# Moving the query scaling to GpSimd and reordering the chunk's value and state matmuls around it

A Trainium2 kernel in raw Bass, reviewed for correctness before it was run.

## The reference

~~~python
import numpy as np
import jax
import jax.numpy as jnp
def _softmax(x, axis=-1):
    return jax.nn.softmax(x, axis=axis)
def _gelu(x):
    return jax.nn.gelu(x, approximate=True)
def _silu(x):
    return jax.nn.silu(x)
def _sigmoid(x):
    return jax.nn.sigmoid(x)
def _layernorm(x, axis=-1, eps=1e-05):
    m = jnp.mean(x, axis=axis, keepdims=True)
    v = jnp.var(x, axis=axis, keepdims=True)
    return (x - m) / jnp.sqrt(v + eps)
def _scatter_add(tgt, idx, src, axis=0):
    return tgt.at[idx].add(src)
def _segment_sum(src, seg, n):
    return jax.ops.segment_sum(src, seg, n)
kernel_name = 'mk_macaron_d1_jaxref_r8_018005'
def setup_inputs(seed: int=0):
    np.random.seed(seed)
    _w = jnp.asarray
    def _L0_attn_setup():
        import jax, jax.numpy as jnp
        import numpy as np
        B, S, D = (8, 128, 128)
        H, HD = (8, 64)
        HID = H * HD
        P = 2 * D
        K = 4
        EPS = 1e-06
        CAP = 15.0
        def _layernorm(x, g, b):
            mu = jnp.mean(x, -1, keepdims=True)
            var = jnp.var(x, -1, keepdims=True)
            return (x - mu) * jax.lax.rsqrt(var + EPS) * g + b
        def _soft_cap(v):
            return CAP * jnp.tanh(v / CAP)
        def _causal_conv_feat(x, w, b):
            L = x.shape[-1]
            xp = jnp.pad(x, ((0, 0), (0, 0), (K - 1, 0)))
            out = b
            for m in range(K):
                out = out + w[m] * xp[..., m:m + L]
            return out
        def _forward(x, ln_g, ln_b, mh_g, mh_b, W_up_l, b_up_l, W_up_r, b_up_r, W_down, b_down, conv_w, conv_b, W_skip, b_skip, W_i, b_i, W_f, b_f, W_o, b_o, W_q, b_q, W_k, b_k, W_v, b_v):
            Bs, Sl, _ = x.shape
            xn = _layernorm(x, ln_g, ln_b)
            x_t = xn @ W_up_l.T + b_up_l
            r_t = xn @ W_up_r.T + b_up_r
            x_c = jax.nn.silu(_causal_conv_feat(x_t, conv_w, conv_b))
            x_skip = x_c @ W_skip.T + b_skip
            q = (x_c @ W_q.T + b_q).reshape(Bs, Sl, H, HD)
            k = (x_c @ W_k.T + b_k).reshape(Bs, Sl, H, HD) / float(np.sqrt(HD))
            v = (x_t @ W_v.T + b_v).reshape(Bs, Sl, H, HD)
            i_pre = _soft_cap(x_c @ W_i.T + b_i)
            f_pre = _soft_cap(x_c @ W_f.T + b_f)
            o = jax.nn.sigmoid(x_t @ W_o.T + b_o)
            def step(carry, inp):
                c, n, m = carry
                qt, kt, vt, it, ft = inp
                m_t = jnp.maximum(ft + m, it)
                ie = jnp.exp(it - m_t)
                fe = jnp.exp(ft - m_t + m)
                c = fe[:, :, None, None] * c + ie[:, :, None, None] * jnp.einsum('bhd,bhe->bhde', vt, kt)
                n = fe[:, :, None] * n + ie[:, :, None] * kt
                num = jnp.einsum('bhde,bhe->bhd', c, qt)
                den = jnp.maximum(jnp.sum(n * qt, -1, keepdims=True), 1.0)
                return ((c, n, m_t), num / den)
            c0 = jnp.zeros((Bs, H, HD, HD), x.dtype)
            n0 = jnp.ones((Bs, H, HD), x.dtype)
            m0 = jnp.zeros((Bs, H), x.dtype)
            seq = tuple((jnp.moveaxis(a, 1, 0) for a in (q, k, v, i_pre, f_pre)))
            _, hs = jax.lax.scan(step, (c0, n0, m0), seq)
            h = o * jnp.moveaxis(hs, 0, 1).reshape(Bs, Sl, HID)
            hn = _layernorm(h.reshape(Bs, Sl, H, HD), mh_g, mh_b).reshape(Bs, Sl, HID)
            out = (hn + x_skip) * jax.nn.silu(r_t)
            return out @ W_down.T + b_down + x
        key = jax.random.key(seed)
        ks = jax.random.split(key, 16)
        def w(kk, shape):
            return jax.random.normal(kk, shape, jnp.float32) / np.sqrt(shape[-1]).astype(np.float32)
        return {'x': jax.random.normal(ks[0], (B, S, D), jnp.float32), 'ln_g': jnp.ones((D,), jnp.float32), 'ln_b': jnp.zeros((D,), jnp.float32), 'mh_g': jnp.ones((H, HD), jnp.float32), 'mh_b': jnp.zeros((H, HD), jnp.float32), 'W_up_l': w(ks[1], (P, D)), 'b_up_l': jnp.zeros((P,), jnp.float32), 'W_up_r': w(ks[2], (HID, D)), 'b_up_r': jnp.zeros((HID,), jnp.float32), 'W_down': w(ks[3], (D, HID)), 'b_down': jnp.zeros((D,), jnp.float32), 'conv_w': jax.random.normal(ks[4], (K,), jnp.float32) * 0.3, 'conv_b': jnp.zeros((), jnp.float32), 'W_skip': w(ks[5], (HID, P)), 'b_skip': jnp.zeros((HID,), jnp.float32), 'W_i': w(ks[6], (H, P)), 'b_i': jnp.zeros((H,), jnp.float32), 'W_f': w(ks[7], (H, P)), 'b_f': jnp.zeros((H,), jnp.float32), 'W_o': w(ks[8], (HID, P)), 'b_o': jnp.zeros((HID,), jnp.float32), 'W_q': w(ks[9], (HID, P)), 'b_q': jnp.zeros((HID,), jnp.float32), 'W_k': w(ks[10], (HID, P)), 'b_k': jnp.zeros((HID,), jnp.float32), 'W_v': w(ks[11], (HID, P)), 'b_v': jnp.zeros((HID,), jnp.float32)}
    _L0_attn_in = _L0_attn_setup()
    def _L0_ffn_setup():
        import jax, jax.numpy as jnp
        import numpy as np
        B, S, H, F, E = (2, 256, 128, 512, 8)
        key = jax.random.key(seed)
        ks = jax.random.split(key, 4)
        x = jax.random.normal(ks[0], (B, S, H), dtype=jnp.float32)
        w_router = jax.random.normal(ks[1], (H, E), dtype=jnp.float32) * 0.02
        w1 = jax.random.normal(ks[2], (E, H, F), dtype=jnp.float32) * 0.02
        b1 = jnp.zeros((E, F), dtype=jnp.float32)
        w2 = jax.random.normal(ks[3], (E, F, H), dtype=jnp.float32) * 0.02
        b2 = jnp.zeros((E, H), dtype=jnp.float32)
        return {'x': x, 'w_router': w_router, 'w1': w1, 'b1': b1, 'w2': w2, 'b2': b2}
    _L0_ffn_in = _L0_ffn_setup()
    _d = {'L0_attn_x': _L0_attn_in['x'], 'L0_attn_ln_g': _L0_attn_in['ln_g'], 'L0_attn_ln_b': _L0_attn_in['ln_b'], 'L0_attn_mh_g': _L0_attn_in['mh_g'], 'L0_attn_mh_b': _L0_attn_in['mh_b'], 'L0_attn_W_up_l': _L0_attn_in['W_up_l'], 'L0_attn_b_up_l': _L0_attn_in['b_up_l'], 'L0_attn_W_up_r': _L0_attn_in['W_up_r'], 'L0_attn_b_up_r': _L0_attn_in['b_up_r'], 'L0_attn_W_down': _L0_attn_in['W_down'], 'L0_attn_b_down': _L0_attn_in['b_down'], 'L0_attn_conv_w': _L0_attn_in['conv_w'], 'L0_attn_conv_b': _L0_attn_in['conv_b'], 'L0_attn_W_skip': _L0_attn_in['W_skip'], 'L0_attn_b_skip': _L0_attn_in['b_skip'], 'L0_attn_W_i': _L0_attn_in['W_i'], 'L0_attn_b_i': _L0_attn_in['b_i'], 'L0_attn_W_f': _L0_attn_in['W_f'], 'L0_attn_b_f': _L0_attn_in['b_f'], 'L0_attn_W_o': _L0_attn_in['W_o'], 'L0_attn_b_o': _L0_attn_in['b_o'], 'L0_attn_W_q': _L0_attn_in['W_q'], 'L0_attn_b_q': _L0_attn_in['b_q'], 'L0_attn_W_k': _L0_attn_in['W_k'], 'L0_attn_b_k': _L0_attn_in['b_k'], 'L0_attn_W_v': _L0_attn_in['W_v'], 'L0_attn_b_v': _L0_attn_in['b_v'], 'L0_ffn_w_router': _L0_ffn_in['w_router'], 'L0_ffn_w1': _L0_ffn_in['w1'], 'L0_ffn_b1': _L0_ffn_in['b1'], 'L0_ffn_w2': _L0_ffn_in['w2'], 'L0_ffn_b2': _L0_ffn_in['b2']}
    _x0 = _d['L0_attn_x']
    _d['L0_attn_x'] = jax.random.normal(jax.random.fold_in(jax.random.key(seed), 1), (4, 512, 128), dtype=_x0.dtype)
    del _x0
    return _d
def reference(L0_attn_x, L0_attn_ln_g, L0_attn_ln_b, L0_attn_mh_g, L0_attn_mh_b, L0_attn_W_up_l, L0_attn_b_up_l, L0_attn_W_up_r, L0_attn_b_up_r, L0_attn_W_down, L0_attn_b_down, L0_attn_conv_w, L0_attn_conv_b, L0_attn_W_skip, L0_attn_b_skip, L0_attn_W_i, L0_attn_b_i, L0_attn_W_f, L0_attn_b_f, L0_attn_W_o, L0_attn_b_o, L0_attn_W_q, L0_attn_b_q, L0_attn_W_k, L0_attn_b_k, L0_attn_W_v, L0_attn_b_v, L0_ffn_w_router, L0_ffn_w1, L0_ffn_b1, L0_ffn_w2, L0_ffn_b2):
    def _L0_attn_ref(x, ln_g, ln_b, mh_g, mh_b, W_up_l, b_up_l, W_up_r, b_up_r, W_down, b_down, conv_w, conv_b, W_skip, b_skip, W_i, b_i, W_f, b_f, W_o, b_o, W_q, b_q, W_k, b_k, W_v, b_v):
        import jax, jax.numpy as jnp
        import numpy as np
        B, S, D = (8, 128, 128)
        H, HD = (8, 64)
        HID = H * HD
        P = 2 * D
        K = 4
        EPS = 1e-06
        CAP = 15.0
        def _layernorm(x, g, b):
            mu = jnp.mean(x, -1, keepdims=True)
            var = jnp.var(x, -1, keepdims=True)
            return (x - mu) * jax.lax.rsqrt(var + EPS) * g + b
        def _soft_cap(v):
            return CAP * jnp.tanh(v / CAP)
        def _causal_conv_feat(x, w, b):
            L = x.shape[-1]
            xp = jnp.pad(x, ((0, 0), (0, 0), (K - 1, 0)))
            out = b
            for m in range(K):
                out = out + w[m] * xp[..., m:m + L]
            return out
        def _forward(x, ln_g, ln_b, mh_g, mh_b, W_up_l, b_up_l, W_up_r, b_up_r, W_down, b_down, conv_w, conv_b, W_skip, b_skip, W_i, b_i, W_f, b_f, W_o, b_o, W_q, b_q, W_k, b_k, W_v, b_v):
            Bs, Sl, _ = x.shape
            xn = _layernorm(x, ln_g, ln_b)
            x_t = xn @ W_up_l.T + b_up_l
            r_t = xn @ W_up_r.T + b_up_r
            x_c = jax.nn.silu(_causal_conv_feat(x_t, conv_w, conv_b))
            x_skip = x_c @ W_skip.T + b_skip
            q = (x_c @ W_q.T + b_q).reshape(Bs, Sl, H, HD)
            k = (x_c @ W_k.T + b_k).reshape(Bs, Sl, H, HD) / float(np.sqrt(HD))
            v = (x_t @ W_v.T + b_v).reshape(Bs, Sl, H, HD)
            i_pre = _soft_cap(x_c @ W_i.T + b_i)
            f_pre = _soft_cap(x_c @ W_f.T + b_f)
            o = jax.nn.sigmoid(x_t @ W_o.T + b_o)
            def step(carry, inp):
                c, n, m = carry
                qt, kt, vt, it, ft = inp
                m_t = jnp.maximum(ft + m, it)
                ie = jnp.exp(it - m_t)
                fe = jnp.exp(ft - m_t + m)
                c = fe[:, :, None, None] * c + ie[:, :, None, None] * jnp.einsum('bhd,bhe->bhde', vt, kt)
                n = fe[:, :, None] * n + ie[:, :, None] * kt
                num = jnp.einsum('bhde,bhe->bhd', c, qt)
                den = jnp.maximum(jnp.sum(n * qt, -1, keepdims=True), 1.0)
                return ((c, n, m_t), num / den)
            c0 = jnp.zeros((Bs, H, HD, HD), x.dtype)
            n0 = jnp.ones((Bs, H, HD), x.dtype)
            m0 = jnp.zeros((Bs, H), x.dtype)
            seq = tuple((jnp.moveaxis(a, 1, 0) for a in (q, k, v, i_pre, f_pre)))
            _, hs = jax.lax.scan(step, (c0, n0, m0), seq)
            h = o * jnp.moveaxis(hs, 0, 1).reshape(Bs, Sl, HID)
            hn = _layernorm(h.reshape(Bs, Sl, H, HD), mh_g, mh_b).reshape(Bs, Sl, HID)
            out = (hn + x_skip) * jax.nn.silu(r_t)
            return out @ W_down.T + b_down + x
        return _forward(x, ln_g, ln_b, mh_g, mh_b, W_up_l, b_up_l, W_up_r, b_up_r, W_down, b_down, conv_w, conv_b, W_skip, b_skip, W_i, b_i, W_f, b_f, W_o, b_o, W_q, b_q, W_k, b_k, W_v, b_v)
    def _L0_ffn_ref(x, w_router, w1, b1, w2, b2):
        import jax, jax.numpy as jnp
        import numpy as np
        B, S, H, F, E = (2, 256, 128, 512, 8)
        Bs, Ss, Hs = x.shape
        n_experts = w1.shape[0]
        logits = jnp.einsum('bsh,he->bse', x, w_router)
        probs = jax.nn.softmax(logits, axis=-1)
        sel = jnp.argmax(probs, axis=-1)
        wgt = jnp.take_along_axis(probs, sel[..., None], axis=-1)[..., 0]
        xt = x.reshape(-1, Hs)
        sel_t = sel.reshape(-1)
        wgt_t = wgt.reshape(-1)
        out = jnp.zeros_like(xt)
        for e in range(n_experts):
            h = jax.nn.relu(xt @ w1[e] + b1[e])
            y = h @ w2[e] + b2[e]
            m = (sel_t == e).astype(xt.dtype) * wgt_t
            out = out + m[:, None] * y
        return out.reshape(Bs, Ss, Hs)
    x = L0_attn_x
    x = x + 0.5 * _L0_ffn_ref(_layernorm(x, axis=-1), L0_ffn_w_router, L0_ffn_w1, L0_ffn_b1, L0_ffn_w2, L0_ffn_b2)
    x = x + _L0_attn_ref(_layernorm(x, axis=-1), L0_attn_ln_g, L0_attn_ln_b, L0_attn_mh_g, L0_attn_mh_b, L0_attn_W_up_l, L0_attn_b_up_l, L0_attn_W_up_r, L0_attn_b_up_r, L0_attn_W_down, L0_attn_b_down, L0_attn_conv_w, L0_attn_conv_b, L0_attn_W_skip, L0_attn_b_skip, L0_attn_W_i, L0_attn_b_i, L0_attn_W_f, L0_attn_b_f, L0_attn_W_o, L0_attn_b_o, L0_attn_W_q, L0_attn_b_q, L0_attn_W_k, L0_attn_b_k, L0_attn_W_v, L0_attn_b_v)
    x = x + 0.5 * _L0_ffn_ref(_layernorm(x, axis=-1), L0_ffn_w_router, L0_ffn_w1, L0_ffn_b1, L0_ffn_w2, L0_ffn_b2)
    return x
_drawn_inputs = setup_inputs
def setup_inputs(seed=0):
    import zlib
    import numpy as np
    out = dict(_drawn_inputs(seed))
    spreads = {'L0_attn_ln_g': (1.0, 0.2),
     'L0_attn_ln_b': (0.0, 0.1),
     'L0_attn_mh_g': (1.0, 0.2),
     'L0_attn_mh_b': (0.0, 0.1),
     'L0_attn_b_up_l': (0.0, 0.1),
     'L0_attn_b_up_r': (0.0, 0.1),
     'L0_attn_b_down': (0.0, 0.1),
     'L0_attn_b_skip': (0.0, 0.27),
     'L0_attn_b_i': (0.0, 0.8),
     'L0_attn_b_f': (0.0, 0.1),
     'L0_attn_b_o': (0.0, 0.715),
     'L0_attn_b_q': (0.0, 0.1),
     'L0_attn_b_k': (0.0, 0.1),
     'L0_attn_b_v': (0.0, 0.1),
     'L0_ffn_b1': (0.0, 0.8),
     'L0_ffn_b2': (0.0, 0.624)}
    factors = {'L0_ffn_w_router': 3.701, 'L0_ffn_w1': 7.197, 'L0_ffn_w2': 5.593}
    for name, (base, spread) in spreads.items():
        noise = np.random.default_rng([zlib.crc32(name.encode()), seed]).standard_normal(out[name].shape)
        drawn = base * np.exp(spread * noise) if base else spread * noise
        out[name] = jnp.asarray(drawn.astype(out[name].dtype))
    for name, factor in factors.items():
        out[name] = (out[name] * factor).astype(out[name].dtype)
    return out
~~~

## The kernel before

This version passed the check below.

Parts that the change does not touch are left out, as marked.

~~~python
import math
from contextlib import ExitStack
import concourse.bass as bass
from concourse import mybir
F32 = mybir.dt.float32
F32R = mybir.dt.float32r
BF16 = mybir.dt.bfloat16
I32 = mybir.dt.int32
U32 = mybir.dt.uint32
ALU = mybir.AluOpType
ACT = mybir.ActivationFunctionType
AX_X = mybir.AxisListType.X
P = 128
D = 128
NT = 16
NB = 4
NC = 4
S = NC * P
NE = 8
F = 512
FC = F // P
NBLK = NT + NE - 1
W1C = F + FC
SLOT = D + 1
SHARE = SLOT + D
SLOT1 = SHARE + 1
RING = 4
H = 8
HD = 64
HID = H * HD
NP_ = H // 2
EARLY = NT - 4
AHEAD = 5
AMID = 6
REGION = NT
NSLOT = NE * REGION + NBLK - AHEAD
FROWS = 4
CAP = 15.0
NEG = -1.0e30
CONST = {}
# ... lines 41 to 45 left out
NCONST = _at
FIRST, KEPT = CONST["mask"][0], CONST["sel"][0]
Q = P // NC
COPIES = Q // 8
COL = {"g": 0, "b": 1, "bshift": 2, "bul": 10, "bq": 12, "bk": 16, "bif": 20}
NCOL = 21
BROW = {"bv": 0, "bo": 512, "br": 1024, "bsk": 1536}
ROW = {"mhb": 0, "mhg": 512, "bdown": 1024, "cw": 1152, "cb": 1156}
NBROW, NROW = 2048, 1157
# ... lines 55 to 71 left out
def macaron(nc, x, consts, colpack, rowpack, w_router, w1, w2, b2, wul, wult, wurt, wqt, wkt, wskt, wvt, wot,
            wift, wdt, out):
    x_v = x.rearrange("(t p) d -> p t d", p=P)
    NFILL = -(-NSLOT // FROWS)
    slots = [nc.dram_tensor(f"slots_{f}", [n * P, w], F32, kind="Internal").ap()
             for f, (n, w) in enumerate(((NBLK, SLOT), (NFILL * FROWS, SLOT1)))]
    by_token = nc.dram_tensor("by_token", [NT * P + NBLK * P, D], F32, kind="Internal").ap()
    with ExitStack() as ctx:
        def sb(name, shape, dt=F32):
            return ctx.enter_context(nc.sbuf_tensor(name, shape, dt))
        def sem(name):
            return ctx.enter_context(nc.semaphore(name))
        bank = [ctx.enter_context(nc.psum_tensor(f"bank{i}", [P, 512], F32)) for i in range(8)]
        with ExitStack() as first:
            def whole(name, shape):
                return first.enter_context(nc.sbuf_tensor(name, shape, F32))
            W2 = whole("W2", [P, NE, FC, D])
            BROWS = whole("BROWS", [P, 4 * HID])
            WQT, WKT, WSKT = (whole(name, [P, 2, HID]) for name in ("WQT", "WKT", "WSKT"))
            whole("UNDER_WVL", [P, 2 * HID])
            WURT = whole("WURT", [P, HID])
            WCT = whole("WCT", [P, 256])
            whole("UNDER_XTL", [P, 512])
            XC = whole("XC", [P, 2, 512])
        with ExitStack() as second:
            second.enter_context(nc.sbuf_tensor("BEFORE_XN1", [P, NE * FC * D + 4 * HID], F32))
            XN1 = second.enter_context(nc.sbuf_tensor("XN1", [P, NT, SLOT1], F32))
        WQH, WKH, WSKH = (sb(name, [P, 2, HID], F32R) for name in ("WQH", "WKH", "WSKH"))
        XCH = sb("XCH", [P, 2, 512], F32R)
        WVH, WOH, WURH, XTH = (sb(name, [P, HID], F32R) for name in ("WVH", "WOH", "WURH", "XTH"))
        WQL, WKL, WSKL = (sb(name, [P, 2, HID], F32R) for name in ("WQL", "WKL", "WSKL"))
        WVL, WOL, WURL = (sb(name, [P, HID], F32R) for name in ("WVL", "WOL", "WURL"))
        WCL = sb("WCL", [P, 256], F32R)
        XTL, XCL = sb("XTL", [P, 512], F32R), sb("XCL", [P, 2, 512], F32R)
        X = sb("X", [P, NT, D])
        K = sb("K", [P, KEPT])
        COLS = sb("COLS", [P, NCOL])
        ROWS = sb("ROWS", [P, NROW])
        W1 = sb("W1", [P, NE, W1C])
        B2 = sb("B2", [P, NE, D])
        WR, WRC = sb("WR", [P, NE]), sb("WRC", [P, NE])
        TZ = sb("TZ", [P, D])
        FOLD = sb("FOLD", [P, 2, D])
        WULT = sb("WULT", [P, 3 + 256])
        WCH = sb("WCH", [P, 256], F32R)
        WIFT, WIF4 = sb("WIFT", [P, 2, 40]), sb("WIF4", [P, 2, 2, Q])
        WVT = sb("WVT", [P, 2, HID])
        WOT = sb("WOT", [P, 2, HID])
        WDT = sb("WDT", [P, FC, D])
        HBX = sb("HBX", [P, 2])
        BSH = sb("BSH", [P, 2, 4])
        IDB = sb("IDB", [P, P], BF16)
        MASKB = sb("MASKB", [P, 512], BF16)
        SKIPB = sb("SKIPB", [65, HID], F32R)
        SK23 = sb("SK23", [P, 2, HID])
        ONESR = sb("ONESR", [65, P], F32R)
        SELQ = sb("SELQ", [P, NC, H * P], BF16)
# ... lines 129 to 139 left out
        XN = [XN0, XN1]
        XNT = sb("XNT", [P, 4, 512])
        ST = sb("ST", [P, NT, 6])
        LNA = sb("LNA", [P, 8, NT])
        EX = sb("EX", [P, NT, NE])
        OH = sb("OH", [P, NT, NE])
        RT = sb("RT", [P, 8, NT])
        TOTE = sb("TOTE", [P, NE, NT])
        INCL = sb("INCL", [P, NE, NT])
        RK = sb("RK", [P, NT, NE])
        CMP = sb("CMP", [P, NE, NT])
        EB = sb("EB", [P, 8, NE])
        BE = sb("BE", [P, 24, NE])
        EIDF = sb("EIDF", [P, 24])
        EID, ROWNO = sb("EID", [P, 24], I32), sb("ROWNO", [P, 24], I32)
        FILL1 = sb("FILL1", [P, FROWS, SLOT])
        TRIB, ONESB, OHB = sb("TRIB", [P, P], BF16), sb("ONESB", [P, P], BF16), sb("OHB", [P, 4, NE], BF16)
        CT = sb("CT", [P, 16, NE])
        ROWF = sb("ROWF", [P, 24])
        POS = sb("POS", [P, NT], U32)
        MHALF = sb("MHALF", [P, NT])
        XB = sb("XB", [P, RING, SLOT])
        IDX = sb("IDX", [P, RING], U32)
        PB = sb("PB", [P, RING])
        XBT = sb("XBT", [P, 2, P])
        W1R = sb("W1R", [P, 2, W1C])
        HT = sb("HT", [P, 2, FC, P])
        YB = sb("YB", [P, RING, D])
        QKT = sb("QKT", [P, 8, 512])
        QT, KT = QKT[:, 0:4, :], QKT[:, 4:8, :]
        FILL = QKT[:, :, :].rearrange("p a n -> p (a n)")[:, 0:NBLK * SLOT].rearrange("p (k w) -> p k w", w=SLOT)
        YG = QT.rearrange("p a (t d) -> p (a t) d", d=D)
        ZB = sb("ZB", [P, 4, D])
        UB = sb("UB", [P, 4, D])
        SA = sb("SA", [P, 4, 6])
        LA = sb("LA", [P, 12, 4])
        YH = XNT[:, 0:2, :]
        TH = XNT[:, 2:4, :]
        TIF = sb("TIF", [P, 2, P])
        F15 = sb("F15", [P, P])
        FL = sb("FL", [P, 2, P])
        AG = sb("AG", [P, 2, P])
        MM = sb("MM", [P, P])
        REST = sb("REST", [P, P])
        MHI, MMID = sb("MHI", [P, P], BF16), sb("MMID", [P, P], BF16)
        M3 = sb("M3", [P, P], BF16)
        ENDS, CARRY = sb("ENDS", [P, 2, NC]), sb("CARRY", [P, 2, NC])
        MIN, MINC = sb("MIN", [P, NC + 1]), sb("MINC", [P, NC])
        PAIR = sb("PAIR", [P, 2])
        GM = sb("GM", [P, 2, NC * NP_])
        IO = sb("IO", [P, 192])
        WHERE = sb("WHERE", [P, 16])
        SELR, DECLQ, HEADS = (sb(name, [P, P]) for name in ("SELR", "DECLQ", "HEADS"))
        CMASK, ROWM, PICK = sb("CMASK", [P, NC]), sb("ROWM", [P, NC * NP_]), sb("PICK", [P, NC, H])
        NMU, BIF = sb("NMU", [P, 2]), sb("BIF", [P, 2])
        AC = sb("AC", [P, NC, H])
        EW = sb("EW", [P, NC, H])
        DEC = sb("DEC", [P, NC, NP_])
        MINB = sb("MINB", [P, NC, NP_])
        E1 = sb("E1", [P, NP_, P])
        QS = sb("QS", [P, NP_, P])
        KW = sb("KW", [P, 2, H, HD])
        VX = sb("VX", [P, 2, H, HD + 1])
        RTH = sb("RTH", [P, HID])
        xn_flat = XN0[:, :, :].rearrange("p t w -> p (t w)")
        OT = xn_flat[:, 0:2 * HID].rearrange("p (i n) -> p i n", i=2)
        GR23 = sb("GR23", [P, 2, HID])
        GR = [xn_flat[:, 2 * HID:3 * HID], xn_flat[:, 3 * HID:4 * HID], GR23[:, 0, :], GR23[:, 1, :]]
        XB1 = xn_flat[:, 2 * HID:2 * HID + RING * SLOT1].rearrange("p (j w) -> p j w", w=SLOT1)
        XBS = [XB, XB1]
        def x_at(f, t):
            return XN1[:, t, SLOT:SHARE] if f == 1 and t >= NT - 2 else X[:, t, :]
        SK = [HT[:, i, :, :].rearrange("p c t -> p (c t)") for i in range(2)] + [SK23[:, i, :] for i in range(2)]
        DT = WVT[:, :, :].rearrange("p i (m t) -> p i m t", t=P)
        PT = WOT[:, :, :].rearrange("p i (m t) -> p i m t", t=P)
        w1r_flat = W1R[:, :, :].rearrange("p i n -> p (i n)")
        H2 = w1r_flat[:, 0:HID].rearrange("p (h d) -> p h d", h=H)
        SQ = w1r_flat[:, HID:2 * HID].rearrange("p (h d) -> p h d", h=H)
        CS = sb("CS", [P, NP_, HD + 1])
        DN = sb("DN", [P, 2, 2, NP_])
        HS = sb("HS", [P, 4, H])
        OUT = sb("OUT", [P, HID])
        B2R = OUT[:, :].rearrange("p (j d) -> p j d", j=RING)
        OUTT = sb("OUTT", [P, FC, P])
        CREDIT = sb("CREDIT", [1, 13])
# ... lines 225 to 261 left out
        rth_ready, m3_ready = sem("rth_ready"), sem("m3_ready")
        dm_full, dm_free, st_full, pt_ready = sem("dm_full"), sem("dm_free"), sem("st_full"), sem("pt_ready")
        hv_full, hv_read, cs_ready, qs_ready = sem("hv_full"), sem("hv_read"), sem("cs_ready"), sem("qs_ready")
        cen_ready, sq_ready, hvar_ready = sem("cen_ready"), sem("sq_ready"), sem("hvar_ready")
        hn_ready, outg_ready = sem("hn_ready"), sem("outg_ready")
        PJ = bank[0:2]
        TR, DM = bank[2], bank[3]
        SB = bank[4:6]
        NB_ = bank[6:8]
        EARLY_LOGITS, EARLY_RANKS = PJ[1], PJ[0]
        LATE_LOGITS, LATE_RANKS = bank[6], bank[7]
        PJ_USES = ["z", "x0", "x1", "v0", "o0", "gates", "r0", "q0", "q1", "q2", "q3", "k0", "k1", "k2", "k3", "s0",
                   *(f"{what}{c}" for c in range(1, NC) for what in "vors")]
        NPJ = len(PJ_USES)
        LAST_USES = [*PJ_USES, "xt0", "xt1", "xt2", "lg", "rk"]
        def pj_uses(b):
            return LAST_USES if isinstance(b, int) and b == NB - 1 else PJ_USES
        TR_USES = ["k0", "k1", "u0", "k2", "u1", "o0", "d0", "k3", "u2", "o1", "d1", "o2", "d2", "o3", "d3"]
        NTR = len(TR_USES)
# ... lines 281 to 286 left out
        DM_USES = ["carry", "columns", *(f"{what}{c}" for c in range(NC) for what in ("even", "odd", "state"))]
        NDM = len(DM_USES)
        def dm_full_at(b, use):
            return dm_full, b * NDM + DM_USES.index(use) + 1
        def dm_read_at(b, use):
            return dm_free, b * NDM + DM_USES.index(use) + 2
        def tr_at(b, use):
# ... lines 294 to 311 left out
        GROUPS = [[(0, NT // 2), (NT // 2, NT)], [(0, NT - 4), (NT - 4, NT)]]
        TAIL = NBLK // RING * RING
        @block.sync
        def _(sp):
# ... lines 316 to 330 left out
            for f in range(2):
                if f == 1:
                    for i in range(NFILL):
                        rows = slots[1][i * FROWS * P:(i + 1) * FROWS * P, :]
                        rows = rows.rearrange("(p k) w -> p k w", p=P)
                        for at in (0, SLOT):
                            sp.dma_start(rows[:, :, at:at + SLOT], FILL1[:, :, :]).then_inc(slots_filled[1], 16)
                    sp.wait_ge(*pj_full_at(NB - 1, "s3"))
                    sp.wait_ge(*tr_read_at(NB - 2, "d3"))
# ... lines 340 to 379 left out
        def _(pool):
            g = nc.gpsimd
            step = Steps(pool, pool_step)
            step.did(g.memset(MHALF[:, :], -0.5))
            def count(at, pattern, base, per_partition):
                n = math.prod(num for _, num in pattern)
                return g.iota(IO[:, at:at + n], pattern, base=base, channel_multiplier=per_partition,
                              allow_small_or_imprecise_dtypes=True)
            step.did(count(0, [[0, 1]], 0, 1))
            step.did(count(1, [[-Q, 3]], -Q, 1))
# ... lines 390 to 398 left out
            def rstd(f, group):
                lo, hi = GROUPS[f][group]
                pool.wait_ge(var_ready[f], group + 1)
                g.tensor_tensor(LNA[:, 5, lo:hi], LNA[:, 4, lo:hi], MHALF[:, lo:hi], ALU.pow).then_inc(rstd_ready[f], 1)
            def token_numbers(f):
# ... lines 404 to 408 left out
            def ffn(f):
                if f == 0:
                    pool.wait_ge(first_loaded, 32)
                    g.tensor_copy(FILL[:, :, D], const("fill")).then_inc(fill_made, 1)
                    rstd(0, 0)
                    rstd(0, 1)
                    g.memset(ZB[:, :, :], 1.0)
                    g.memset(VX[:, :, :, :], 1.0).then_inc(cleared, 1)
                    token_numbers(0)
                    pool.wait_ge(slots_filled[0], 16)
                    pool.wait_ge(pos_ready[0], 1)
                    pool.wait_ge(xn_ready[0], NT)
                    scatter(0, 0, NT, scattered[0])
                else:
                    pool.wait_ge(pos_ready[1], 2)
                    pool.wait_ge(share_ready, 2)
                    pool.wait_ge(x_copied[1], 16)
                    pool.wait_ge(*tr_read_at(NB - 1, "d3"))
                    pool.wait_ge(xn_ready[1], NT)
                    scatter(1, EARLY, NT, scattered[1])
                for k in range(NBLK):
                    j = k % RING
                    pool.wait_ge(y_ready[f], k + 1)
                    number = bass.IndirectOffsetOnAxis(ap=IDX[:, j:j + 1], axis=0)
                    if f == 0:
                        ins = g.indirect_dma_start(out=by_token, out_offset=number, in_=YB[:, j, :], in_offset=None)
                    else:
                        ins = g.indirect_dma_start(out=out, out_offset=number, in_=YB[:, j, :], in_offset=None,
                                                   bounds_check=NT * P - 1, oob_is_err=False)
                    ins.then_inc(y_sent[f][j], 16)
            def norms(b):
                pool.wait_ge(a_var, 2 * b + 1)
                g.tensor_tensor(LA[:, 7, :], LA[:, 5, :], MHALF[:, 0:4], ALU.pow).then_inc(a_rstd, 1)
                pool.wait_ge(a_var, 2 * b + 2)
                g.tensor_tensor(LA[:, 6, :], LA[:, 4, :], MHALF[:, 0:4], ALU.pow).then_inc(a_rstd, 1)
            def roots(b, c):
                pool.wait_ge(hvar_ready, b * NC + c + 1)
                g.tensor_tensor(HS[:, 3, :], HS[:, 2, :], MHALF[:, 0:H], ALU.pow).then_inc(roots_ready, 1)
            def sequence(b, last):
                if not last:
                    norms(b + 1)
                else:
                    rstd(1, 0)
                roots(b, 0)
                roots(b, 1)
                if not last:
                    roots(b, 2)
                    roots(b, 3)
                    return
                pool.wait_ge(*pj_full_at(b, "s3"))
                token_numbers(1)
                roots(b, 2)
                pool.wait_ge(slots_filled[1], 32 * NFILL)
                pool.wait_ge(x_copied[0], 16)
                pool.wait_ge(pos_ready[1], 1)
                pool.wait_ge(share_ready, 1)
                pool.wait_ge(xn_ready[1], EARLY)
                scatter(1, 0, AMID, scattered_early)
                roots(b, 3)
                scatter(1, AMID, EARLY, scattered_early)
                rstd(1, 1)
            ffn(0)
            pool.wait_ge(cols_loaded, 48)
            norms(0)
            with pool.Fori(0, NB - 1) as b:
                sequence(b, False)
            sequence(NB - 1, True)
            ffn(1)
        @block.scalar
        def _(act):
# ... lines 479 to 594 left out
            def head_columns(b):
# ... lines 596 to 601 left out
                a.activation(DEC[:, :, :], per_chunk[:, 0], ACT.Exp).then_inc(dm_free, 1)
                act.wait_ge(*dm_read_at(b, "columns"))
            def take(b, c, what):
                act.wait_ge(*pj_full_at(b, f"{what}{c}"))
                i = pj_bank(f"{what}{c}")
                if what == "v":
                    a.activation(VX[:, c % 2, :, 0:HD], PJ[i][:, :].rearrange("p (h d) -> p h d", h=H), ACT.Copy)\
                        .then_inc(pj_free[i], 1)
                elif what == "o":
# ... lines 611 to 613 left out
                else:
                    a.activation(SK[c], PJ[i][:, :], ACT.Copy).then_inc(pj_free[i], 1)
            def decays(b, c, hf):
                n = b * NC + c
                act.wait_ge(pt_ready, 2 * n + 1)
                act.wait_ge(*dm_full_at(b, f"{('even', 'odd')[hf]}{c}"))
                for m in range(4):
                    h = 2 * m + hf
                    ins = a.activation(DT[:, hf, m, :], DM[:, m * P:(m + 1) * P], ACT.Exp, bias=AC[:, c, h:h + 1])
                ins.then_inc(dm_free, 1)
            def state_decays(b, c):
                n = b * NC + c
                act.wait_ge(qs_ready, n + 1)
                act.wait_ge(*dm_full_at(b, f"state{c}"))
                for m in range(4):
                    ins = a.activation(E1[:, m, :], DM[:, m * P:(m + 1) * P], ACT.Exp, bias=MINB[:, c, m:m + 1])
                ins.then_inc(dm_free, 1)
            def squares(b, c):
# ... lines 632 to 715 left out
        def _(pe):
            t_ = nc.tensor
            def mm(o, l, r, start=True, stop=True):
                return t_.matmul(o, l, r, start=start, stop=stop, skip_group_check=True)
            def mm3(o, l, r, start=True, stop=True):
                mm(o, l[0], r[0], start, False)
                mm(o, l[0], r[1], False, False)
# ... lines 723 to 739 left out
            def logits(f, q):
# ... lines 741 to 744 left out
                else:
                    dst = LATE_LOGITS
                    pe.wait_ge(xt_copied[f], 1)
                    pe.wait_ge(hv_read, NB * NC + 1)
                for t in range(4 * q, 4 * q + 4):
                    for half in range(0, P, HD):
# ... lines 751 to 769 left out
            def late_ranks():
# ... lines 771 to 773 left out
                oh = OHB[:, :, :].rearrange("p t e -> p (t e)")
                mm(LATE_RANKS[:, 0:n * NE], TRIB[:, :], oh, True, False)
                for i in range(1, n):
                    mm(LATE_RANKS[:, i * NE:n * NE], ONESB[:, :], oh[:, 0:(n - i) * NE], False, i == n - 1)
                for i in range(n):
                    ins = mm(LATE_RANKS[:, n * NE:(n + 1) * NE], ONESB[:, :], oh[:, i * NE:(i + 1) * NE], i == 0, i == n - 1)
# ... lines 780 to 783 left out
            def ffn(f):
# ... lines 785 to 799 left out
                else:
# ... lines 801 to 811 left out
                    mm(bank[5][:, 0:256], TZ[:, :], WCT[:, :])
                    mm(bank[6][:, :], TZ[:, :], WURT[:, :], True, False)
                    mm(bank[6][:, :], ident[0:1, :], row("br", HID)[0:1, :], False, True).then_inc(fold_full, 1)
                    pe.wait_ge(folds_ready, 3)
                    for i, w, bias in ((7, WVT, "bv"), (4, WOT, "bo")):
                        for j in range(2):
                            mm(bank[i][:, :], FOLD[:, j, :], w[:, j, :], j == 0, False)
                        mm(bank[i][:, :], ident[0:1, :], row(bias, HID)[0:1, :], False, True).then_inc(fold_full, 1)
                    pe.wait_ge(bif_scaled, 1)
                    for i in range(2):
# ... lines 822 to 884 left out
            def head_x(b):
                pe.wait_ge(xt_high, b + 1)
                for j in range(2):
                    at = slice(j * P, (j + 1) * P)
                    dst = pj_wait(b, f"x{j}")
                    mm(dst[:, :], WCH[:, at], XTH[:, :], True, False)
                    mm(dst[:, :], WCL[:, at], XTH[:, :], False, False)
                    if j == 0:
                        pe.wait_ge(*pj_read_at(b, "z"))
                    mm(dst[:, :], WCH[:, at], XTL[:, :], False, True).then_inc(pj_full, 1)
            def head_gates(b):
                pe.wait_ge(xc_ready, b + 2)
# ... lines 897 to 907 left out
            def head_qk(b, high, low, name, between=None, at_=1):
                if name == "q":
                    pe.wait_ge(xc_high, b + 1)
                for m in range(4):
                    if m == at_ and between:
                        between()
                    dst = pj_wait(b, f"{name}{m}")
                    at = slice(m * P, (m + 1) * P)
                    if name == "q" and m == 0:
                        for j in range(2):
                            mm(dst[:, :], high[:, j, at], XCH[:, j, :], j == 0, False)
                            mm(dst[:, :], low[:, j, at], XCH[:, j, :], False, False)
                        pe.wait_ge(xc_low, b + 1)
                        for j in range(2):
                            ins = mm(dst[:, :], high[:, j, at], XCL[:, j, :], False, j == 1)
                        ins.then_inc(pj_full, 1)
                        continue
# ... lines 925 to 940 left out
            def project(b, c, what):
                at = slice(c * P, (c + 1) * P)
                if what == "s":
                    parts = [((XCH[:, j, at], XCL[:, j, at]), (WSKH[:, j, :], WSKL[:, j, :])) for j in range(2)]
# ... lines 945 to 948 left out
                if what == "s":
                    mm(dst[:, :], ONESR[:, :], SKIPB[:, :], True, False)
                for n, (x_, w_) in enumerate(parts):
                    ins = mm3(dst[:, :], x_, w_, what != "s" and n == 0, n == len(parts) - 1)
                ins.then_inc(pj_full, 1)
            def decays(b, c, hf):
                dm_wait(b, f"{('even', 'odd')[hf]}{c}")
                mm(DM[:, :], IDB[:, :], MASKB[:, :], True, False)
                for m in range(4):
                    h = 2 * m + hf
                    ins = mm(DM[:, m * P:(m + 1) * P], SELQ[:, c, h * P:(h + 1) * P], M3[:, :], False, m == 3)
                ins.then_inc(dm_full, 1)
            def state_decays(b, c):
                dm_wait(b, f"state{c}")
                for m in range(4):
                    ins = mm(DM[:, m * P:(m + 1) * P], SELQ[:, c, 2 * m * P + HD:2 * m * P + HD + P], M3[:, :])
                ins.then_inc(dm_full, 1)
            def scores(b, c):
# ... lines 967 to 969 left out
                for m in range(4):
                    for hf in range(2):
                        rows = slice(hf * HD, (hf + 1) * HD)
                        ins = mm(SB[hf][:, m * P:(m + 1) * P], KT[rows, m, c * P:(c + 1) * P],
                                 QT[rows, m, c * P:(c + 1) * P])
                        if m == 3:
                            ins.then_inc(st_full, 1)
            def from_state(b, c):
                n = b * NC + c
                if c == 0:
                    pe.wait_ge(cs_ready, b + 1)
                else:
                    pe.wait_ge(*tr_read_at(b, f"u{c - 1}"))
                pe.wait_ge(hv_read, n + 1)
                pe.wait_ge(qs_ready, n + 2)
                for m in range(4):
                    for hf in range(2):
                        rows = slice(hf * HD, (hf + 1) * HD)
                        for half in [slice(0, P)] if m == 0 else [slice(0, HD), slice(HD, P)]:
                            mm(NB_[hf][half, m * 65:(m + 1) * 65], QS[rows, m, half], CS[rows, m, :], m == 0, False)
            def to_state(b, c):
                pe.wait_ge(*pj_read_at(b, f"v{c}"))
                pe.wait_ge(*tr_read_at(b, f"k{c}"))
                dst = tr_wait(b, f"u{c}")
                for h in range(H):
                    rows = slice((h % 2) * HD, (h % 2 + 1) * HD)
                    ins = mm(dst[rows, (h // 2) * 65:(h // 2 + 1) * 65], KW[:, c % 2, h, :], VX[:, c % 2, h, :])
                ins.then_inc(tr_full, 1)
            def values(b, c):
                pe.wait_ge(*pj_read_at(b, f"v{c}"))
                for hf in range(2):
                    pe.wait_ge(pt_ready, 2 * (b * NC + c) + hf + 2)
                    for m in range(4):
                        for half in (slice(0, HD), slice(HD, P)):
                            ins = mm(NB_[hf][half, m * 65:(m + 1) * 65], PT[:, hf, m, half], VX[:, c % 2, 2 * m + hf, :],
                                     False, True)
                    ins.then_inc(hv_full, 1)
            def transpose_out(b, c):
                pe.wait_ge(outg_ready, b * NC + c + 2)
                dst = tr_wait(b, f"o{c}")
                for m in range(4):
                    ins = t_.transpose(dst[:, m * P:(m + 1) * P], OUT[:, m * P:(m + 1) * P], ident)
                ins.then_inc(tr_full, 1)
            def down_out(b, c):
                dst = tr_wait(b, f"d{c}")
                for m in range(4):
                    ins = mm(dst[:, 0:D], OUTT[:, m, :], WDT[:, m, :], m == 0, m == 3)
                ins.then_inc(tr_full, 1)
            def chunk(b, c, last):
# ... lines 1019 to 1045 left out
                    state_decays(b, c)
                    head_gates(b + 1)
                if last and c == 3:
                    early_logits(2)
                elif more:
                    state_decays(b, c)
                if nxt:
                    project(*nxt, "r")
                if more:
                    project(b, c + 1, "s")
                if c == 2 and not last:
                    head_z(b + 1)
                from_state(b, c)
                if more:
                    to_state(b, c)
                if last and c == 3:
                    early_ranks()
                values(b, c)
                if last and c == 2:
                    xn_channels(1, 0)
                    xn_channels(1, 1)
                if c == 2 and not last:
                    head_x(b + 1)
            def open_sequence(b, between=None):
                head_columns(b)
                if between:
                    between()
                scores(b, 0)
                pe.wait_ge(m3_ready, b + 1)
                decays(b, 0, 0)
# ... lines 1076 to 1120 left out
            with pe.Fori(0, NB - 1) as b:
                sequence(b, False)
            sequence(NB - 1, True)
            ffn(1)
        @block.vector
        def _(dve):
# ... lines 1127 to 1235 left out
            def early_rows():
# ... lines 1237 to 1240 left out
                do(v.tensor_tensor(CT[:, 4, :], CT[:, 4, :], CT[:, 2, :], ALU.min))
                rows(0, AHEAD, 0.0)
                numbers(0, AHEAD)
            def numbers(at, n):
# ... lines 1245 to 1247 left out
            def ended(at, n, ends):
# ... lines 1249 to 1251 left out
                step.settle()
            def rows(at, n, first):
                do(v.tensor_tensor(BE[:, 0:n, :], BE[:, 0:n, :],
                                   CT[:, 9, :].unsqueeze(1).to_broadcast([P, n, NE]), ALU.mult))
# ... lines 1256 to 1432 left out
            def attn_setup():
# ... lines 1434 to 1467 left out
                v.memset(CREDIT[:, 11:12], 0.0).then_inc(skip_bias_ready, 1)
                for i, s in enumerate((*pj_free, tr_free, xc_ready, pt_ready, dm_free, hv_read,
                                       outg_ready, hn_ready, qs_ready)):
                    v.memset(CREDIT[:, i:i + 1], 0.0).then_inc(s, 1)
                v.memset(MIN[:, :], 0.0).then_inc(attn_consts, 1)
# ... lines 1473 to 1531 left out
            def reset_state():
                did(v.memset(CS[:, :, 0:HD], 0.0))
                v.memset(CS[:, :, HD:HD + 1], 1.0).then_inc(cs_ready, 1)
            def gate_scans(b):
                dve.wait_ge(*pj_read_at(b, "gates"))
# ... lines 1537 to 1543 left out
            def gate_rows(b):
                dve.wait_ge(*dm_full_at(b, "carry"))
                v.tensor_copy(CARRY[:, :, :].rearrange("p i c -> p (i c)"), DM[:, 0:2 * NC]).then_inc(dm_free, 1)
                dve.wait_ge(*dm_read_at(b, "carry"))
                do(v.tensor_tensor_scan(MIN[:, 1:NC + 1], CARRY[:, 1, :], CARRY[:, 0, :], 0.0, ALU.max, ALU.add))
                do(v.tensor_tensor(MINC[:, :], MIN[:, 0:NC], CMASK[:, :], ALU.mult))
# ... lines 1550 to 1564 left out
            def take_k(b, c):
                if c == 0:
                    dve.wait_ge(*dm_read_at(b, "columns"))
                dve.wait_ge(*tr_full_at(b, f"k{c}"))
                v.tensor_tensor(KW[:, c % 2, :, :], TR[:, :].rearrange("p (h d) -> p h d", h=H),
                                bc(EW[:, c, :], [P, H, HD]), ALU.mult).then_inc(tr_free, 1)
            def take_r(b, c):
                dve.wait_ge(rth_ready, b * NC + c + 1)
                i = pj_bank(f"r{c}")
                v.scalar_tensor_tensor(out=GR[c], in0=RTH[:, :], scalar=1.0, in1=PJ[i][:, :],
                                       op0=ALU.add, op1=ALU.mult).then_inc(pj_free[i], 1)
            def weigh(b, c, hf):
                n = b * NC + c
                dve.wait_ge(st_full, 2 * n + hf + 1)
                dve.wait_ge(*dm_read_at(b, f"{('even', 'odd')[hf]}{c}"))
                v.tensor_tensor(PT[:, hf, :, :].rearrange("p m t -> p (m t)"), SB[hf][:, :],
                                DT[:, hf, :, :].rearrange("p m t -> p (m t)"), ALU.mult).then_inc(pt_ready, 1)
            def scale_q(b, c):
                n = b * NC + c
                dve.wait_ge(*dm_read_at(b, f"state{c}"))
                v.tensor_tensor(QS[:, :, :], QT[:, :, c * P:(c + 1) * P], E1[:, :, :], ALU.mult).then_inc(qs_ready, 1)
            def new_state(b, c):
                dve.wait_ge(*tr_full_at(b, f"u{c}"))
                if c == 0:
                    dve.wait_ge(cs_ready, b + 1)
                do(v.tensor_tensor(CS[:, :, :], CS[:, :, :], bc(DEC[:, c, :], [P, NP_, HD + 1]), ALU.mult))
                v.tensor_tensor(CS[:, :, :], CS[:, :, :], TR[:, 0:260].rearrange("p (m d) -> p m d", m=4),
                                ALU.add).then_inc(tr_free, 1)
                dve.wait_ge(*tr_read_at(b, f"u{c}"))
            def centre(b, c):
                n = b * NC + c
                sums = [NB_[hf][:, 0:260].rearrange("p (m d) -> p m d", m=4) for hf in range(2)]
                h2 = H2[:, :, :].rearrange("p (m two) d -> p two m d", two=2)
                for hf in range(2):
                    dve.wait_ge(hv_full, 2 * n + hf + 1)
                    did(v.tensor_scalar(DN[:, 0, hf, :], sums[hf][:, :, HD], 1.0, 2.0, ALU.max, ALU.mult))
                step.settle()
                do(v.reciprocal(DN[:, 1, :, :], DN[:, 0, :, :]))
                did(v.tensor_tensor(h2[:, 0], sums[0][:, :, 0:HD], bc(DN[:, 1, 0, :], [P, NP_, HD]), ALU.mult))
                step.settle()
                v.tensor_tensor(h2[:, 1], sums[1][:, :, 0:HD], bc(DN[:, 1, 1, :], [P, NP_, HD]), ALU.mult)\
                 .then_inc(hv_read, 1)
                dve.wait_ge(hv_read, n + 2)
                dve.wait_ge(*pj_read_at(b, f"o{c}"))
                flat = H2[:, :, :].rearrange("p h d -> p (h d)")
# ... lines 1610 to 1657 left out
                    to = x_at(1, 4 * b + c)
                v.tensor_tensor(to, t, TR[:, 0:D], ALU.add).then_inc(tr_free, 1)
            def chunk(b, c, last):
                more = c < NC - 1
                if c:
                    weigh(b, c, 0)
                else:
                    take_k(b, 0)
                if last and c == 3:
                    last_addend(b)
                    weigh(b, 3, 1)
                    last_gate_scale()
                    scale_q(b, 3)
                    early_choice()
                if c >= 2:
                    update_x(b, c - 2)
                if c:
                    variance(b, c - 1)
                if more:
                    take_k(b, c + 1)
                if last and c == 3:
                    shares(1, 0, EARLY)
                    early_firsts()
                    early_route()
                else:
                    weigh(b, c, 1)
                    scale_q(b, c)
                if c == 3 and not last:
                    low_xc(b + 1)
                    take_r(b + 1, 0)
                    gate_scans(b + 1)
                if more:
                    take_r(b, c + 1)
                if last and c == 0:
                    layer_moments(1, 0)
                if last and c == 2:
                    shift(1, 0)
                if c == 0 and not last:
                    norm_moments(b + 1)
# ... lines 1697 to 1741 left out
            PER = 74
            with dve.Fori(0, NB - 1) as b:
                step.loop(b, PER)
                sequence(b, False)
            step.looped(NB - 1)
            sequence(NB - 1, True)
            dve.wait_ge(*tr_read_at(NB - 1, "d3"))
            ffn(1)
def _shape_constants(np):
# ... lines 1751 to 1758 left out
    put("mask", np.tile(np.where(p <= c, 0.0, NEG), (1, 4)))
# ... lines 1760 to 1763 left out
    put("rev", np.tile(NE - np.arange(NE), (P, 1)))
    put("thr", np.tile(P * np.arange(NT), (P, 1)))
    put("fill", NT * P + P * np.arange(NBLK)[None, :] + p)
    put("token", P * np.arange(NT)[None, :] + p)
    put("blk", np.tile(np.arange(24), (P, 1)))
    put("reset", np.tile(np.arange(S) % P != 0, (P, 1)))
    put("reset16", np.tile(np.arange(NE * NT) % NT != 0, (P, 1)))
    return k
def kernel(**inputs):
# ... lines 1773 to 1788 left out
    cols[0:H, COL["bif"]], cols[32:32 + H, COL["bif"]] = a["b_i"], a["b_f"]
    rows = np.concatenate([a["b_v"], a["b_o"], a["b_up_r"], a["b_skip"], a["mh_b"].ravel(), a["mh_g"].ravel(),
                           a["b_down"], a["conv_w"], a["conv_b"].reshape(1)])
    gates = np.zeros((P, 2, 40), np.float32)
    gates[:, :, 0:H], gates[:, :, 32:32 + H] = kmajor(a["W_i"]), kmajor(a["W_f"])
    w1 = np.concatenate([a["f_w1"].transpose(1, 0, 2), a["f_b1"].reshape(NE, FC, P).transpose(2, 0, 1)], axis=2)
    arrays = {
        "x": a["x"].reshape(NT * P, D), "consts": _shape_constants(np), "colpack": cols, "rowpack": rows,
        "w_router": a["f_w_router"], "w1": w1, "w2": a["f_w2"].reshape(NE, FC, P, D).transpose(2, 0, 1, 3),
        "b2": a["f_b2"], "wul": a["W_up_l"].reshape(2, P, D).transpose(1, 0, 2),
# ... lines 1799 to 1801 left out
    }
    nc = _bacc.Bacc("TRN2", target_bir_lowering=False, num_devices=1)
    args = []
    for name, v in arrays.items():
        arrays[name] = v = np.ascontiguousarray(v)
        args.append(nc.dram_tensor(name, v.shape, _mybir.dt.from_np(v.dtype), kind="ExternalInput").ap())
    args.append(nc.dram_tensor("out", (NT * P, D), F32, kind="ExternalOutput").ap())
# ... lines 1809 to 1812 left out
~~~

## The change

The change takes `scale_q`, the product of `QT` and the state decays `E1`, off the busy vector engine and gives it to GpSimd, which has idle time between its small `roots` calls. Because `QS` may then arrive later, the tensor engine computes `values` first and adds the contribution of the carried state, `from_state`, last. The bank-clearing matmul, the `hv_read` wait and the `hv_full` increments move with the new first and last writers of the `NB_` banks.

~~~diff
--- before.py
+++ after.py
@@ -443,19 +443,29 @@
                 g.tensor_tensor(LA[:, 6, :], LA[:, 4, :], MHALF[:, 0:4], ALU.pow).then_inc(a_rstd, 1)
             def roots(b, c):
                 pool.wait_ge(hvar_ready, b * NC + c + 1)
                 g.tensor_tensor(HS[:, 3, :], HS[:, 2, :], MHALF[:, 0:H], ALU.pow).then_inc(roots_ready, 1)
+            def scale_q(b, c):
+                n = b * NC + c
+                pool.wait_ge(st_full, 2 * n + 2)
+                pool.wait_ge(*dm_read_at(b, f"state{c}"))
+                g.tensor_tensor(QS[:, :, :], QT[:, :, c * P:(c + 1) * P], E1[:, :, :], ALU.mult).then_inc(qs_ready, 1)
             def sequence(b, last):
+                scale_q(b, 0)
                 if not last:
                     norms(b + 1)
                 else:
                     rstd(1, 0)
                 roots(b, 0)
+                scale_q(b, 1)
                 roots(b, 1)
+                scale_q(b, 2)
                 if not last:
                     roots(b, 2)
+                    scale_q(b, 3)
                     roots(b, 3)
                     return
+                scale_q(b, 3)
                 pool.wait_ge(*pj_full_at(b, "s3"))
                 token_numbers(1)
                 roots(b, 2)
                 pool.wait_ge(slots_filled[1], 32 * NFILL)
@@ -979,15 +989,16 @@
                 if c == 0:
                     pe.wait_ge(cs_ready, b + 1)
                 else:
                     pe.wait_ge(*tr_read_at(b, f"u{c - 1}"))
-                pe.wait_ge(hv_read, n + 1)
                 pe.wait_ge(qs_ready, n + 2)
                 for m in range(4):
                     for hf in range(2):
                         rows = slice(hf * HD, (hf + 1) * HD)
-                        for half in [slice(0, P)] if m == 0 else [slice(0, HD), slice(HD, P)]:
-                            mm(NB_[hf][half, m * 65:(m + 1) * 65], QS[rows, m, half], CS[rows, m, :], m == 0, False)
+                        for half in (slice(0, HD), slice(HD, P)):
+                            ins = mm(NB_[hf][half, m * 65:(m + 1) * 65], QS[rows, m, half], CS[rows, m, :], False, True)
+                        if m == 3:
+                            ins.then_inc(hv_full, 1)
             def to_state(b, c):
                 pe.wait_ge(*pj_read_at(b, f"v{c}"))
                 pe.wait_ge(*tr_read_at(b, f"k{c}"))
                 dst = tr_wait(b, f"u{c}")
@@ -996,15 +1007,15 @@
                     ins = mm(dst[rows, (h // 2) * 65:(h // 2 + 1) * 65], KW[:, c % 2, h, :], VX[:, c % 2, h, :])
                 ins.then_inc(tr_full, 1)
             def values(b, c):
                 pe.wait_ge(*pj_read_at(b, f"v{c}"))
+                pe.wait_ge(hv_read, b * NC + c + 1)
                 for hf in range(2):
                     pe.wait_ge(pt_ready, 2 * (b * NC + c) + hf + 2)
                     for m in range(4):
-                        for half in (slice(0, HD), slice(HD, P)):
-                            ins = mm(NB_[hf][half, m * 65:(m + 1) * 65], PT[:, hf, m, half], VX[:, c % 2, 2 * m + hf, :],
-                                     False, True)
-                    ins.then_inc(hv_full, 1)
+                        for half in [slice(0, P)] if m == 0 else [slice(0, HD), slice(HD, P)]:
+                            mm(NB_[hf][half, m * 65:(m + 1) * 65], PT[:, hf, m, half], VX[:, c % 2, 2 * m + hf, :],
+                               m == 0, False)
             def transpose_out(b, c):
                 pe.wait_ge(outg_ready, b * NC + c + 2)
                 dst = tr_wait(b, f"o{c}")
                 for m in range(4):
@@ -1054,14 +1065,14 @@
                 if more:
                     project(b, c + 1, "s")
                 if c == 2 and not last:
                     head_z(b + 1)
-                from_state(b, c)
+                values(b, c)
                 if more:
                     to_state(b, c)
                 if last and c == 3:
                     early_ranks()
-                values(b, c)
+                from_state(b, c)
                 if last and c == 2:
                     xn_channels(1, 0)
                     xn_channels(1, 1)
                 if c == 2 and not last:
@@ -1578,12 +1589,8 @@
                 dve.wait_ge(st_full, 2 * n + hf + 1)
                 dve.wait_ge(*dm_read_at(b, f"{('even', 'odd')[hf]}{c}"))
                 v.tensor_tensor(PT[:, hf, :, :].rearrange("p m t -> p (m t)"), SB[hf][:, :],
                                 DT[:, hf, :, :].rearrange("p m t -> p (m t)"), ALU.mult).then_inc(pt_ready, 1)
-            def scale_q(b, c):
-                n = b * NC + c
-                dve.wait_ge(*dm_read_at(b, f"state{c}"))
-                v.tensor_tensor(QS[:, :, :], QT[:, :, c * P:(c + 1) * P], E1[:, :, :], ALU.mult).then_inc(qs_ready, 1)
             def new_state(b, c):
                 dve.wait_ge(*tr_full_at(b, f"u{c}"))
                 if c == 0:
                     dve.wait_ge(cs_ready, b + 1)
@@ -1666,9 +1673,8 @@
                 if last and c == 3:
                     last_addend(b)
                     weigh(b, 3, 1)
                     last_gate_scale()
-                    scale_q(b, 3)
                     early_choice()
                 if c >= 2:
                     update_x(b, c - 2)
                 if c:
@@ -1680,9 +1686,8 @@
                     early_firsts()
                     early_route()
                 else:
                     weigh(b, c, 1)
-                    scale_q(b, c)
                 if c == 3 and not last:
                     low_xc(b + 1)
                     take_r(b + 1, 0)
                     gate_scans(b + 1)
~~~

## The check

The check is the build for the chip, then a run in the instruction-level simulator with its race detector on. The run must end, and the outputs must be finite and agree with the reference within bounds. The ways it can end:

A. it passes
B. a data race: two accesses to the same memory (SBUF, PSUM or DRAM) that nothing orders, a PSUM bank conflict among them
C. a semaphore race: a wait that different increments can meet, or an increment or clear that is not ordered with a wait and can change what the wait sees
D. deadlock or hang: instructions wait on each other for ever, whether the build finds the cycle, the simulator stops, or the run times out
E. NaN or inf turns up in an output or on the way
F. wrong values: finite, but they differ from the reference by more than the check allows
G. a read of memory that was never written or still holds another tile's data, or an access out of bounds
H. the build refuses the kernel: no space, an operand or instruction that the hardware rules do not allow, or a check of the builder such as low-precision accumulation
I. the chip stops the program with an error

## The review, before the run

**CS, the carried state (highest risk).** `from_state(b, c)` reads `CS[rows, m, :]` as left by chunk c-1. `new_state(b, c)` on the vector engine overwrites `CS` in place once `dve.wait_ge(*tr_full_at(b, f"u{c}"))` is met.

Before the change the tensor engine issued `from_state`, `to_state`, `values`. Matmuls complete in program order (the Trainium skill's TensorE page), so the `tr_full` of `u{c}` proved that the reads of `CS` were over.

After the change the order is `values`, `to_state`, `from_state`. `u{c}` is now signalled before `from_state` starts, and `from_state` still has to wait for GpSimd at `pe.wait_ge(qs_ready, n + 2)`. Nothing in `new_state` waits for `hv_full` or any other sign that `from_state(b, c)` has finished.

Take b=0, c=0. `to_state` signals `u0` and the vector engine multiplies `CS` by `DEC`, while the tensor engine waits for `qs_ready >= 2` and then reads `CS`. This is an unordered write and read, and the value read may already be the next chunk's state. The same holds for c=1 and c=2 in every sequence. For c=3 there is no `to_state`.

The only rescue is `centre(b, c)` running before `new_state(b, c)` on the vector engine, since `centre` waits for `hv_full >= 2n+2`. That call order is in the omitted lines. The old placement of `to_state` ahead of `values` suggests the opposite order. `from_state` already waited for a `qs_ready` issued after `weigh(b, c, 1)`, so early `to_state` bought nothing except an early `new_state`.

**NB_ banks.** `values` now waits `hv_read >= n+1` before its first write. Its m=0 matmul covers all 128 partitions with start set, which clears the written bits of the bank in all four quadrants (the Trainium skill's PSUM page). Later columns overwrite and `from_state` accumulates. Each row half writes its own bank. Safe.

**hv_full.** There are two increments per chunk, at m=3 for hf=0 and then hf=1. They match `2 * n + hf + 1` in `centre`. When the first fires, bank 6 is finished and only bank 7 is still written. Safe.

**qs_ready.** One credit comes from the vector engine, then one increment per chunk from GpSimd. GpSimd's first increment follows the scalar engine's wait for `n + 1 = 1`, so it follows the credit. Safe.

**QT.** The added `st_full >= 2n+2` puts the read after `scores`, hence after `QT` was filled. `QT` for b+1 comes from q matmuls that should follow `from_state(b, 3)` on the tensor engine. Likely safe.

**QS reuse.** For c=1, 2 and the non-last c=3, `roots(b, c-1)` precedes the write and implies `centre(b, c-1)`. In the last sequence at c=3, the `state3` wait follows matmuls issued after `from_state(b, 2)`. Safe.

**E1 reuse.** The scalar engine still waits `qs_ready >= n+1`. Safe.

**Waits the vector engine lost.** `M3` for b+1 is written after the `gates` and `carry` waits. `head_gates(b + 1)` follows `state_decays(b, 3)` on the tensor engine, so the old reader is done. Safe. `PER = 74` counts `step` increments, and the old `scale_q` used none.

**Deadlock.** GpSimd runs `roots(b, c-1)` before `scale_q(b, c)`. The vector engine issues `variance(b, c-1)` before it needs chunk c's `hv_full`. In the last sequence `scale_q(b, 3)` precedes `roots(b, 2)`, matching the old vector order. No cycle found.

**Operands.** GpSimd touches only SBUF fp32 tensors of equal shape [128, 4, 128]. Legal. The numerics differ only in summation order.

The least trusted place is the `to_state` call left between `values` and `from_state`.

A 0.28, B 0.60, C 0.02, D 0.03, E 0.01, F 0.04, G 0.01, H 0.01, I 0.00

Forecast: B

## The result

The version failed with a data race.

~~~text
RaceCondition: Single-core race (core 0)
WRITE(CS) without proper synchronization with prior op READ(CS) which is PE instruction #521, but this WRITE is only synchronized with PE instructions through #519.
Prior Instruction I-2743 :  PE Matmult out=[dt.float32@bank6_set+32768:[[512, 64], [1, 65]]] in=[dt.float32@CS_set:[[260, 64], [1, 65]], dt.float32@QS_set+64:[[512, 64], [1, 64]]] start_tensor_calc=False stop_tensor_calc=True tile_size=(64, 64) tile_position=(0, 64) 
Current Instruction I-5196 : DVE TensorTensor wait:S[cs_ready]>=R[DVE_tmp_5129] out=[dt.float32@CS_set:[[260, 128], [1, 260]]] in=[dt.float32@CS_set:[[260, 128], [1, 260]], dt.float32@DEC_set:[[16, 128], [1, 4], [0, 65]]] op=AluOpType.mult  update:S[dve_step]++1
~~~

## The repair

A later version passed the same check. Against the failing version:

~~~diff
--- before.py
+++ after.py
@@ -988,19 +988,19 @@
                 n = b * NC + c
                 if c == 0:
                     pe.wait_ge(cs_ready, b + 1)
                 else:
                     pe.wait_ge(*tr_read_at(b, f"u{c - 1}"))
                 pe.wait_ge(qs_ready, n + 2)
                 for m in range(4):
                     for hf in range(2):
                         rows = slice(hf * HD, (hf + 1) * HD)
-                        for half in (slice(0, HD), slice(HD, P)):
+                        for half in [slice(0, P)] if m == 0 else [slice(0, HD), slice(HD, P)]:
                             ins = mm(NB_[hf][half, m * 65:(m + 1) * 65], QS[rows, m, half], CS[rows, m, :], False, True)
                         if m == 3:
                             ins.then_inc(hv_full, 1)
             def to_state(b, c):
                 pe.wait_ge(*pj_read_at(b, f"v{c}"))
                 pe.wait_ge(*tr_read_at(b, f"k{c}"))
                 dst = tr_wait(b, f"u{c}")
                 for h in range(H):
                     rows = slice((h % 2) * HD, (h % 2 + 1) * HD)
@@ -1061,23 +1061,23 @@
                 elif more:
                     state_decays(b, c)
                 if nxt:
                     project(*nxt, "r")
                 if more:
                     project(b, c + 1, "s")
                 if c == 2 and not last:
                     head_z(b + 1)
                 values(b, c)
-                if more:
-                    to_state(b, c)
                 if last and c == 3:
                     early_ranks()
                 from_state(b, c)
+                if more:
+                    to_state(b, c)
                 if last and c == 2:
                     xn_channels(1, 0)
                     xn_channels(1, 1)
                 if c == 2 and not last:
                     head_x(b + 1)
             def open_sequence(b, between=None):
                 head_columns(b)
                 if between:
                     between()
~~~

## Which parts matter

Each of these was run through the same check:

- only the part of the repair at lines 997 to 997 (from `for half in (slice(0, HD), slice(HD, P)):`) of the failing version: failed with a data race, as before
- only the part of the repair at lines 1070 to 1071 (from `if more:`) of the failing version: deadlocked ("DeadlockException: Deadlock detected! / simulate(): machine quiescent with 15 timeline(s) still parked — deadlock: /   core 0 I-1146: parked on SemWait { wait: SyncWait { sync_type: semaphore, id: 231, ant_name: Some("cen_ready"), wait_mode: sem_ge_reg, wait_value: None, wait_reg: Some("Activation_tmp_1103") }, receive_overhead_ns: 8 }")
- only the part of the repair at lines 1075 to 1075 (from `if last and c == 2:`) of the failing version: failed with a data race, as before
- the repair without its part at lines 997 to 997 (from `for half in (slice(0, HD), slice(HD, P)):`) of the failing version: passed the check
- the repair without its part at lines 1070 to 1071 (from `if more:`) of the failing version: failed with a data race, as before
- the repair without its part at lines 1075 to 1075 (from `if last and c == 2:`) of the failing version: deadlocked ("DeadlockException: Deadlock detected! / simulate(): machine quiescent with 15 timeline(s) still parked — deadlock: /   core 0 I-1146: parked on SemWait { wait: SyncWait { sync_type: semaphore, id: 231, ant_name: Some("cen_ready"), wait_mode: sem_ge_reg, wait_value: None, wait_reg: Some("Activation_tmp_1103") }, receive_overhead_ns: 8 }")

## Why

The fault is the place of `to_state(b, c)` between `values(b, c)` and `from_state(b, c)` in the tensor engine's chunk. `from_state` reads `CS[rows, m, :]`. `new_state` on the vector engine overwrites `CS` in place. The waits that `new_state` has in front of that write are `dve.wait_ge(*tr_full_at(b, f"u{c}"))` and, at c = 0, `dve.wait_ge(cs_ready, b + 1)`.

In the passing version the tensor engine issued `from_state`, `to_state`, `values`. The `tr_full` increment of `u{c}` sits on the last matmul of `to_state`. Matmuls complete in order, so that increment also proved that the reads of `CS` were over. Nothing else in the lines shown did. In the failing version the increment sits on a matmul issued before `from_state`, and `from_state` must still wait at `pe.wait_ge(qs_ready, n + 2)` for GpSimd.

The message can be placed:

- The write is a `mult` of `CS` by `DEC`, the first instruction of `new_state`. It carries a wait on `cs_ready`, which `new_state` has only under `if c == 0:`. The wait value is a register, so the instruction lies in the `Fori` body, where `b` is not a Python number. Which trip of `b` is not shown.
- The read writes `bank6` at +32768 = 64 × 512, which is partition 64, column 0. It reads `QS` at +64. That is m = 0, hf = 0 and the second `half`, so the second matmul of a `from_state`.
- The write is ordered with the tensor engine only through #519. If #519 is the last matmul of `to_state`, #520 and #521 are the first two of `from_state`. The numbers fit this, though #519 and #520 are not printed.

The report also answers a question the left-out lines leave open. Had `centre(b, 0)` run before `new_state(b, 0)`, its wait for `hv_full` would have covered all of `from_state(b, 0)`. It did not.

The repair moves `to_state` behind `from_state`. Its two halves are the deletion at 1070 to 1071 and the insertion at 1075, and both are needed:

- With only the insertion, or the repair without the deletion, the early `to_state` stays and the race stays.
- With only the deletion, or the repair without the insertion, no `to_state` remains, so nothing signals `u{c}`. In code order on the vector engine, `new_state(b, 0)` comes before the wait in `centre(b, 0)` that covers `from_state`. `new_state` then waits for a `tr_full` count that its producer no longer posts. The scalar engine is printed as parked on `cen_ready`, which by its name is signalled from `centre`. That increment, and the spot where the vector engine stops, are not shown.

The move is a real cure. `u{c}` again fires after every read of `CS` in that chunk, so `new_state` cannot start early.

The change at line 997, for each `hf` one matmul over all 128 output partitions for m = 0 instead of two halves, has nothing to do with the fault. Alone it leaves the race, and the repair passes without it.

Only one report is printed, so the runs do not show whether c = 1 and c = 2 also raced. By the code they have the same gap unless an earlier wait on the vector engine covers it. Keeping the early `to_state` and making `new_state` wait for `hv_full` would be another ordering: not run.

## On a chip

It could do harm on a chip: `from_state` may read a state already decayed, or already holding this chunk's addition, and give finite wrong values with no error. This rests on the code and on the Trainium skill, "Trainium Architecture — The Big Picture", which says that the engines run in parallel and are ordered only by semaphores. How often the timing would expose it is not shown.

## The review in hindsight

The review named the fault and the letter. The deciding step was to ask what the `tr_full` increment of `u{c}` had proved before the change: "Before the change the tensor engine issued `from_state`, `to_state`, `values`." It then saw that the new order sends the signal before the reads, and that "Nothing in `new_state` waits for `hv_full` or any other sign that `from_state(b, c)` has finished."

It worked the case b=0, c=0. The report's `cs_ready` wait confirms c = 0 and leaves the trip of `b` open.

It also stated what could have saved the version, `centre` ahead of `new_state`, and that this call order was not visible. It argued against that rescue from the old placement of `to_state`: since `from_state` already waited for the vector engine's later `qs_ready`, issuing `to_state` ahead of `values` could serve only an early `new_state`. The race report bears out the call order it inferred.

The places it closed as safe or likely safe, the `NB_` banks, `hv_full`, `qs_ready`, `QS`, `QT`, `E1` and `M3`, raised nothing in the repaired version, which passed with all of them unchanged except for the split of the m = 0 matmul. No real flaw is visible.

## What to carry to other kernels

When instructions on one engine are reordered, list for each semaphore increment every earlier read and write that it proved finished by program order, not just the result it names. Here `u{c}` announced a new addend and also, silently, the end of the reads of `CS`. For a buffer updated in place, find the wait in front of the overwrite and check that its increment still comes after the last reader has finished.
